# Four-layer graph network with attention and filter convolutions over 64 graphs

A Trainium2 kernel in raw Bass, and a series of changes to it. Each change is traced through the code, then its result is given.

The kernel pipelines 64 graphs through the engines, four graphs per loop trip, with ring buffers of four or two slots and counting semaphores that order producers and consumers. The layer results stay in SBUF, in `agg_all` and `x3_all`, for a last phase. That phase reuses the space of `Z` for `absz`, `expz`, `lnz`, `ssp`, `res` and `fin`, each with four slots, and treats the graphs as 16 items of `QUAD` graphs. In each period `a` to `f` are six consecutive items at six stages: TensorE multiplies, Scalar computes Abs, Exp, Ln and the final scaling, Vector forms `ssp`, `res` and the moments, Pool computes the reciprocal deviation, and Sync stores `fin`. A verdict over the inputs selects a slower general path through `engine.If`.

## The inputs

The reference program's inputs, by name, type and shape:

~~~text
x: float32 [64, 128, 128]
adj: float32 [64, 128, 128]
L0_gnn_W: float32 [128, 128]
L0_gnn_a: float32 [256]
L1_gnn_W: float32 [128, 128]
L1_gnn_a: float32 [256]
L2_gnn_W_l: float32 [128, 128]
L2_gnn_W_r: float32 [128, 128]
L2_gnn_w_attn: float32 [16]
L3_gnn_widths: float32 [20]
L3_gnn_offsets: float32 [20]
L3_gnn_w_in2f: float32 [128, 128]
L3_gnn_fw1: float32 [20, 128]
L3_gnn_fb1: float32 [128]
L3_gnn_fw2: float32 [128, 128]
L3_gnn_fb2: float32 [128]
L3_gnn_ow1: float32 [128, 128]
L3_gnn_ob1: float32 [128]
L3_gnn_ow2: float32 [128, 128]
L3_gnn_ob2: float32 [128]
~~~

## The kernel

This version passes the check below. Parts that the changes do not touch are left out, as marked.

~~~python
import math
from contextlib import ExitStack
import concourse.bass as bass
from concourse import mybir
FP32 = mybir.dt.float32
BF16 = mybir.dt.bfloat16
I32 = mybir.dt.int32
ALU = mybir.AluOpType
ACT = mybir.ActivationFunctionType
X = mybir.AxisListType.X
B = 64
N = 128
F = 128
H = 8
FH = F // H
R = 20
SLOPE = 0.2
EPS = 1e-5
LOG2 = math.log(2.0)
CUTOFF = 5.0
CUT0 = 1.0
CUT1 = 0.5 * (math.cos(math.pi / CUTOFF) + 1.0)
QUAD = 4
QUADS = B // QUAD
MASKED = 1.0e30
ROUNDER = 1.5 * 2.0 ** 23
RING = 4
STEPS = 8
LAST_STAGE = 4
X3_KEPT = 16 + 16 * B // 2
HE = FH + 1
TILES = 16
DVE_TILES = [9] * STEPS
ACT_TILES = [2, 1, 2, 1, 2, 1, 2, 1]
class Item:
    def __init__(self, turn, offset, body=RING, total=B):
        self.turn, self.offset, self.body, self.total = turn, offset, body, total
        self.static = isinstance(turn, int)
        self.slot4, self.slot2 = offset % 4, offset % 2
    def there(self):
        return not self.static or 0 <= self.body * self.turn + self.offset < self.total
    def count(self, per_item=1, plus=0):
        return (self.body * per_item) * self.turn + (per_item * self.offset + plus)
    def loads(self, slots=RING):
        return (16 * self.body // slots) * self.turn + 16 * (self.offset // slots + 1)
    def columns(self, width=F):
        start = (self.body * width) * self.turn + width * self.offset
        return slice(start, start + width) if self.static else bass.ds(start, width)
    def pick(self, array):
        if self.static:
            return array[self.body * self.turn + self.offset]
        return array[bass.ds(self.body * self.turn + self.offset, 1)].rearrange("a n f -> (a n) f")
class Chain:
    def __init__(self, semaphore, names, turns):
        self.semaphore, self.names, self.turns = semaphore, names.split(), turns
    def after(self, name, outer, turn=0):
        stages = len(self.names)
        index = 0 if name == "start" else self.names.index(name) + 1
        return (stages * self.turns + 1) * outer + stages * turn + (index + 1)
GRAPH_STAGES = """
# ... lines 61 to 70 left out
PAIR_STAGES = "added lrelu summed kept"
ROW_STAGES = """
    offset squares exponents rest radial hidden bias abs exp ln softplus ssp filter
    size cosine raised cut weighed messages kept"""
def wait(engine, semaphore, value, most=None):
    if isinstance(value, int):
        if value <= 0:
            return
        if most is not None:
            value = min(value, most)
    engine.wait_ge(semaphore, value)
def build(nc, x, adj, W0, a0, W1, a1, W_l, W_r, w_attn, widths, offsets, w_in2f, fw1, fb1, fw2, fb2,
          ow1, ob1, ow2, ob2, ident_in, heads_in, out):
    ctx = ExitStack()
    with ctx:
        def sb(name, shape, dt=FP32):
            return ctx.enter_context(nc.sbuf_tensor(name, shape, dt))
        def sem(name):
            return ctx.enter_context(nc.semaphore(name))
# ... lines 90 to 147 left out
        Z = sb("Z", [F, 2, 4, TILES, N])
# ... lines 149 to 166 left out
        bank = [ctx.enter_context(nc.psum_tensor(f"bank{i}", [128, 512], FP32)) for i in range(8)]
        X0, X1, X2, T = bank[0], bank[1], bank[2], bank[3]
        GL = bank[4:6]
        E = bank[6:8]
# ... lines 171 to 247 left out
        s_nm2 = sem("att2_done")
        s_act2 = sem("act2_done")
        s_sm2 = sem("sum2_done")
        s_st2 = sem("stats2")
        s_ag2 = sem("var2")
        s_ve2 = sem("var2_eps")
        s_rd2 = sem("rstd2")
        s_x3 = sem("x3_done")
        s_x3k = [sem(f"x3_kept{i}") for i in range(2)]
        s_x3T = sem("x3_adj_transposed")
        s_x3C = sem("x3_adj_copied")
        s_y3 = sem("y3_projected")
        s_y3C = sem("y3_copied")
        s_ag3 = sem("aggregated3")
        s_ys = sem("ysum_done")
        s_agC = sem("agg_kept")
        s_cst = sem("minus_half_set")
        s_bz = sem("out_hidden")
        s_bzb = sem("out_hidden_bias")
        s_ba = sem("out_abs")
        s_be = sem("out_exp")
        s_bl = sem("out_log")
        s_bmx = sem("out_ssp")
        s_bo = sem("out_projected")
        s_xr = sem("out_row_added")
        s_br = sem("out_residual")
        s_bs = sem("out_stats")
        s_bv = sem("out_var")
        s_bve = sem("out_var_eps")
        s_brd = sem("out_rstd")
        s_bnb = sem("out_shift")
        s_by = sem("out_normed")
        s_store = [sem(f"stored{i}") for i in range(4)]
        space = Z[:, :, :, :, :].rearrange("p a b c j -> p (a b c j)")
        def last(k):
            return space[:, k * 4 * QUAD * N:(k + 1) * 4 * QUAD * N].rearrange("p (a n) -> p a n", a=4)
        absz, expz, lnz, ssp, res, fin = (last(k) for k in range(6))
        mom = sb("mom", [N, 4, QUAD, 16])
        block = ctx.enter_context(nc.Block())
        def bcast(ap, shape):
            return ap.to_broadcast(shape)
        hidden = [X0, X1, GL[0], GL[1]]
        outs = [X2, T, E[0], E[1]]
        def in_last_phase(engine, period):
            for turn in range(2):
                for u in range(4):
                    period(turn, u)
            with engine.Fori(2, QUADS // 4) as turn:
                for u in range(4):
                    period(turn, u)
            for u in range(5):
                period(QUADS // 4, u)
        def fours_of(turn, u):
            return (Item(turn, u - k, 4, QUADS) for k in range(6))
        def last_phase_sync(sp):
            def period(turn, u):
                a, b, c, d, e, f = fours_of(turn, u)
                if f.there():
                    source = fin[:, f.slot4, :].rearrange("p (g f) -> p g f", g=QUAD)
                    if f.static:
                        first = QUAD * (4 * f.turn + f.offset)
                        to = out[first:first + QUAD]
                    else:
                        to = out[bass.ds(QUAD * 4 * f.turn + QUAD * f.offset, QUAD)]
                    wait(sp, s_by, f.count(plus=1))
                    sp.dma_start(to.rearrange("g n f -> n g f"), source).then_inc(s_store[f.slot4], 16)
            in_last_phase(sp, period)
            for k in range(4):
                sp.wait_ge(s_store[k], 16 + 16 * QUADS // 4)
        def last_phase_tensor(pe):
            mm = nc.tensor.matmul
            pe.wait_ge(s_agC, B)
            pe.wait_ge(s_e2, 2 * B)
            def period(turn, u):
                a, b, c, d, e, f = fours_of(turn, u)
                if a.there():
                    mm(hidden[a.slot4][:, :], ow1s[:, :], agg_all[:, a.columns(QUAD * N)], start=True, stop=True)\
                        .then_inc(s_bz, 1)
                if c.there():
                    wait(pe, s_bmx, c.count(plus=1))
                    for g in range(QUAD):
                        ins = mm(outs[c.slot4][:, g * F:(g + 1) * F], ssp[:, c.slot4, g * N:(g + 1) * N], ow2s[:, :],
                                 start=True, stop=True)
                    ins.then_inc(s_bo, 1)
            in_last_phase(pe, period)
        def last_phase_scalar(act):
            A = nc.scalar.activation
            nc.scalar.preload_act_table_set("natural_log_exp_and_others")
            def period(turn, u):
                a, b, c, d, e, f = fours_of(turn, u)
                def normed(groups):
                    for g in groups:
                        ins = A(fin[:, f.slot4, g * F:(g + 1) * F], res[:, f.slot4, g * F:(g + 1) * F], ACT.Identity,
                                scale=mom[:, f.slot4, g, 9:10], bias=mom[:, f.slot4, g, 10:11])
                    return ins
                if b.there():
                    wait(act, s_bz, b.count(plus=1))
                    wait(act, s_zu, B * STEPS)
                    A(absz[:, b.slot4, :], hidden[b.slot4][:, :], ACT.Abs, bias=vec[:, 6:7]).then_inc(s_ba, 1)
                if f.there():
                    wait(act, s_bnb, f.count(plus=1))
                    wait(act, s_store[f.slot4], f.loads(4))
                    normed((0,))
                if b.there():
                    wait(act, s_ba, b.count(plus=1))
                    A(expz[:, b.slot4, :], absz[:, b.slot4, :], ACT.Exp, scale=-1.0).then_inc(s_be, 1)
                if f.there():
                    normed((1,))
                if b.there():
                    wait(act, s_be, b.count(plus=1))
                    A(lnz[:, b.slot4, :], expz[:, b.slot4, :], ACT.Ln, bias=1.0).then_inc(s_bl, 1)
                if f.there():
                    normed((2, 3)).then_inc(s_by, 1)
            in_last_phase(act, period)
        def last_phase_vector(dve):
            V = nc.vector
            dve.wait_ge(s_x3k[0], X3_KEPT)
            dve.wait_ge(s_x3k[1], X3_KEPT)
            def period(turn, u):
                a, b, c, d, e, f = fours_of(turn, u)
                if c.there():
                    wait(dve, s_bl, c.count(plus=1))
                    V.scalar_tensor_tensor(ssp[:, c.slot4, :], hidden[c.slot4][:, :], vec[:, 8:9], lnz[:, c.slot4, :],
                                           ALU.max, ALU.add).then_inc(s_bmx, 1)
                if d.there():
                    wait(dve, s_bo, d.count(plus=1))
                    wait(dve, s_xr, d.count(plus=1))
                    wait(dve, s_by, d.count(plus=-3))
                    V.tensor_tensor(res[:, d.slot4, :], outs[d.slot4][:, :], x3_all[:, d.columns(QUAD * F)],
                                    ALU.add).then_inc(s_br, 1)
                    wait(dve, s_br, d.count(plus=1))
                    for g in range(QUAD):
                        ins = V.bn_stats(mom[:, d.slot4, g, 0:6], res[:, d.slot4, g * F:(g + 1) * F])
                    ins.then_inc(s_bs, 1)
                    wait(dve, s_bs, d.count(plus=1))
                if e.there():
                    wait(dve, s_brd, e.count(plus=1))
                    V.scalar_tensor_tensor(mom[:, e.slot4, :, 10], mom[:, e.slot4, :, 6], -1.0,
                                           mom[:, e.slot4, :, 9], ALU.mult, ALU.mult).then_inc(s_bnb, 1)
                if d.there():
                    for g in range(QUAD):
                        ins = V.bn_aggr(mom[:, d.slot4, g, 6:8], mom[:, d.slot4, g, 0:6])
                    ins.then_inc(s_bv, 1)
            in_last_phase(dve, period)
        def last_phase_pool(pool):
            G = nc.gpsimd
            pool.wait_ge(s_x3k[0], X3_KEPT)
            pool.wait_ge(s_x3k[1], X3_KEPT)
            def period(turn, u):
                a, b, c, d, e, f = fours_of(turn, u)
                if b.there():
                    kept = x3_all[:, b.columns(QUAD * F)].rearrange("p (g f) -> p g f", g=QUAD)
                    G.tensor_tensor(kept, kept, bcast(rowb[:, :].rearrange("p (k f) -> p k f", k=1), [N, QUAD, F]),
                                    ALU.add).then_inc(s_xr, 1)
                if d.there():
                    wait(pool, s_bv, d.count(plus=1))
                    G.tensor_tensor(mom[:, d.slot4, :, 8], mom[:, d.slot4, :, 7], epses[:, :], ALU.add)\
                        .then_inc(s_bve, 1)
                    wait(pool, s_bve, d.count(plus=1))
                    G.tensor_tensor(mom[:, d.slot4, :, 9], mom[:, d.slot4, :, 8], halves[:, :], ALU.pow)\
                        .then_inc(s_brd, 1)
            in_last_phase(pool, period)
        s_verdict = sem("verdict_parts")
        s_vsum = sem("verdict_summed")
        s_flag = sem("flag_ready")
        s_gx = sem("general_x_loaded")
        s_ga = sem("general_adj_loaded")
        s_gd = sem("general_rows_loaded")
# ... lines 416 to 420 left out
        def room(cols):
            used[0] += cols
            assert used[0] <= 2 * 4 * TILES * N
            return space[:, used[0] - cols:used[0]]
# ... lines 425 to 439 left out
        def four(ap):
            return ap.rearrange("p (q j) -> p q j", j=N)
        def general_sync(sp):
            every_row = adj.rearrange("g i j -> (g i) j")
            with sp.Fori(0, B) as g:
                sp.dma_start(g_x[0], x[bass.ds(g, 1)].rearrange("a n f -> (a n) f")).then_inc(s_gx, 16)
                sp.dma_start(g_adj, adj[bass.ds(g, 1)].rearrange("a n f -> (a n) f")).then_inc(s_ga, 16)
                with sp.Fori(0, N // 4) as i:
                    four_rows = every_row[bass.ds(N * g + 4 * i, 4)].rearrange("(a q) j -> a q j", a=1)
                    sp.wait_ge(rows3.semaphore, rows3.after("start", g, i))
                    sp.dma_start(four(g_d), four_rows.to_broadcast([N, 4, N])).then_inc(s_gd, 16)
                sp.wait_ge(graph.semaphore, graph.after("layer3", g))
                sp.dma_start(out[bass.ds(g, 1)].rearrange("a n f -> (a n) f"), g_x[4]).then_inc(s_gout, 16)
                sp.wait_ge(s_gout, 16 * g + 16)
                sp.sem_inc(graph.semaphore, 1)
        def general_tensor(pe):
            mm = nc.tensor.matmul
            turn = nc.tensor.transpose
            done = graph.semaphore
            with pe.Fori(0, B) as g:
# ... lines 460 to 483 left out
                with pe.Fori(0, N // 4) as i:
                    pe.wait_ge(pairs.semaphore, pairs.after("lrelu", g, i))
                    for k in range(4):
                        ins = mm(X1[:, k * H:(k + 1) * H], g_pairL[:, k * N:(k + 1) * N], g_sgn,
                                 start=True, stop=True)
                    ins.then_inc(pairs.semaphore, 1)
                pe.wait_ge(done, graph.after("pairs", g))
                for h in range(H):
                    ins = turn((X0, X1)[h // 4][:, h % 4 * N:(h % 4 + 1) * N],
                               g_e.rearrange("p (i h) -> p i h", h=H)[:, :, h], ident[:, :])
                ins.then_inc(done, 1)
                pe.wait_ge(done, graph.after("sums2", g))
                for h in range(H):
                    ins = turn((X0, X1)[h // 4][:, h % 4 * N:(h % 4 + 1) * N], g_e2[:, h * N:(h + 1) * N],
                               ident[:, :])
                ins.then_inc(done, 1)
                pe.wait_ge(done, graph.after("probsT2_kept", g))
                for h in range(H):
                    ins = mm(X2[:, h * FH:(h + 1) * FH], g_e[:, h * N:(h + 1) * N], g_grn[:, h * FH:(h + 1) * FH],
                             start=True, stop=True)
                ins.then_inc(done, 1)
                pe.wait_ge(done, graph.after("layer2", g))
                turn(X0[:, 0:N], g_x[3], ident[:, :]).then_inc(done, 1)
                pe.wait_ge(done, graph.after("turned3_kept", g))
                mm(X0[:, 0:N], win[:, :], g_xT, start=True, stop=True).then_inc(done, 1)
                with pe.Fori(0, N // 4) as i:
                    pe.wait_ge(rows3.semaphore, rows3.after("radial", g, i))
                    mm(X1[:, :], w1f[:, :], g_rad[0:R, :], start=True, stop=True).then_inc(rows3.semaphore, 1)
                    pe.wait_ge(rows3.semaphore, rows3.after("ssp", g, i))
                    mm(X2[:, :], w2f[:, :], g_w, start=True, stop=True).then_inc(rows3.semaphore, 1)
                pe.wait_ge(done, graph.after("rows", g))
# ... lines 515 to 518 left out
        def general_scalar(act):
            A = nc.scalar.activation
            done = graph.semaphore
            with act.Fori(0, B) as g:
                for layer in range(2):
# ... lines 524 to 527 left out
                    A(g_score, X0[:, 2 * F:2 * F + N], (ACT.Tanh, ACT.Identity)[layer], bias=g_h[:, F:F + 1])\
                        .then_inc(done, 1)
                    act.wait_ge(done, graph.after(f"max{layer}", g))
                    A(g_prob, g_masked, ACT.Exp, bias=g_small[:, 0:1], accum_out=g_small[:, 1:2]).then_inc(done, 1)
                    act.wait_ge(done, graph.after(f"probsT{layer}", g))
                    A(g_probT, X2[:, 0:N], ACT.Copy).then_inc(done, 1)
# ... lines 534 to 539 left out
                with act.Fori(0, N // 4) as i:
                    act.wait_ge(pairs.semaphore, pairs.after("summed", g, i))
                    A(g_e[:, bass.ds(4 * H * i, 4 * H)], X1[:, 0:4 * H], ACT.Copy).then_inc(pairs.semaphore, 1)
                act.wait_ge(done, graph.after("shifted2", g))
                A(g_e, g_e2, ACT.Exp).then_inc(done, 1)
# ... lines 545 to 551 left out
                with act.Fori(0, N // 4) as i:
                    act.wait_ge(rows3.semaphore, rows3.after("rest", g, i))
                    A(g_rad[0:R, :], g_dif[0:R, :], ACT.Exp).then_inc(rows3.semaphore, 1)
                    act.wait_ge(rows3.semaphore, rows3.after("bias", g, i))
                    A(g_y, g_z, ACT.Abs).then_inc(rows3.semaphore, 1)
                    act.wait_ge(rows3.semaphore, rows3.after("abs", g, i))
                    A(g_y, g_y, ACT.Exp, scale=-1.0).then_inc(rows3.semaphore, 1)
                    act.wait_ge(rows3.semaphore, rows3.after("exp", g, i))
                    A(g_y, g_y, ACT.Ln, bias=1.0).then_inc(rows3.semaphore, 1)
                    act.wait_ge(rows3.semaphore, rows3.after("filter", g, i))
                    A(g_turn, g_turn, ACT.Abs).then_inc(rows3.semaphore, 1)
                    act.wait_ge(rows3.semaphore, rows3.after("size", g, i))
                    A(g_turn, g_turn, ACT.Sin, scale=-2.0 * math.pi, bias=g_bias[:, 0:1]).then_inc(rows3.semaphore, 1)
                act.wait_ge(done, graph.after("bias3", g))
                A(g_mix, g_norm, ACT.Abs).then_inc(done, 1)
                act.wait_ge(done, graph.after("abs3", g))
                A(g_mix, g_mix, ACT.Exp, scale=-1.0).then_inc(done, 1)
                act.wait_ge(done, graph.after("exp3", g))
                A(g_mix, g_mix, ACT.Ln, bias=1.0).then_inc(done, 1)
        def general_pool(pool):
            G = nc.gpsimd
            done = graph.semaphore
            with pool.Fori(0, B) as g:
                for layer in range(4):
                    pool.wait_ge(done, graph.after(f"var{layer}", g))
                    G.tensor_tensor(g_small[:, 10:11], g_small[:, 9:10], epses[:, 0:1], ALU.add).then_inc(done, 1)
                    pool.wait_ge(done, graph.after(f"vareps{layer}", g))
                    G.tensor_tensor(g_small[:, 11:12], g_small[:, 10:11], halves[:, 0:1], ALU.pow).then_inc(done, 1)
        def general_vector(dve):
            V = nc.vector
            done = graph.semaphore
            def normalize(g, layer):
                dve.wait_ge(done, graph.after(f"added{layer}", g))
                V.bn_stats(g_small[:, 2:8], g_sum).then_inc(done, 1)
                dve.wait_ge(done, graph.after(f"moments{layer}", g))
                dve.sem_inc(done, 1)
                V.bn_aggr(g_small[:, 8:10], g_small[:, 2:8]).then_inc(done, 1)
                dve.wait_ge(done, graph.after(f"rstd{layer}", g))
                V.tensor_scalar(g_x[layer + 1], g_sum, g_small[:, 8:9], g_small[:, 11:12],
                                ALU.subtract, ALU.mult).then_inc(done, 1)
# ... lines 592 to 596 left out
            with dve.Fori(0, B) as g:
# ... lines 598 to 601 left out
                for layer in range(2):
# ... lines 603 to 611 left out
                    else:
                        V.scalar_tensor_tensor(g_masked, g_score, SLOPE, g_score, ALU.mult, ALU.max)\
                            .then_inc(done, 1)
                        dve.wait_ge(done, graph.after("lrelu1", g))
                    V.tensor_reduce(g_small[:, 0:1], g_masked, X, ALU.max, negate=True).then_inc(done, 1)
                    dve.wait_ge(done, graph.after(f"attended{layer}", g))
                    V.tensor_reduce(g_small[:, 13:14], g_adjT, X, ALU.add)
# ... lines 619 to 629 left out
                    else:
# ... lines 631 to 633 left out
                        dve.wait_ge(done, graph.after("mixed1", g))
                        V.scalar_tensor_tensor(g_act, g_mix, SLOPE, g_mix, ALU.mult, ALU.max).then_inc(done, 1)
                        dve.wait_ge(done, graph.after("act1", g))
                        V.tensor_tensor(g_sum, g_act, g_x[1], ALU.add).then_inc(done, 1)
                    normalize(g, layer)
                dve.wait_ge(done, graph.after("projected2_kept", g))
                dve.sem_inc(pairs.semaphore, 1)
                with dve.Fori(0, N // 4) as i:
                    dve.wait_ge(pairs.semaphore, pairs.after("start", g, i))
# ... lines 643 to 659 left out
                V.tensor_scalar(g_mix, g_none, -1.0, 1.0, ALU.mult, ALU.add)
                V.tensor_reduce(g_small[:, 16:16 + H], four(g_e), X, ALU.max, negate=True).then_inc(done, 1)
                dve.wait_ge(done, graph.after("max2", g))
                V.tensor_tensor(four(g_e2), four(g_e),
# ... lines 664 to 677 left out
                dve.wait_ge(done, graph.after("norm2", g))
                V.scalar_tensor_tensor(g_act, g_norm, SLOPE, g_norm, ALU.mult, ALU.max).then_inc(done, 1)
                dve.wait_ge(done, graph.after("act2", g))
                V.tensor_tensor(g_sum, g_act, g_x[2], ALU.add).then_inc(done, 1)
                normalize(g, 2)
                dve.wait_ge(done, graph.after("projected3_kept", g))
                dve.sem_inc(rows3.semaphore, 1)
                with dve.Fori(0, N // 4) as i:
                    step = rows3.semaphore
# ... lines 687 to 690 left out
                    V.tensor_scalar(g_cut, g_d, CUTOFF, None, ALU.is_lt).then_inc(step, 1)
                    dve.wait_ge(step, rows3.after("offset", g, i))
                    V.tensor_tensor(g_dif[0:R, :], g_dif[0:R, :], g_dif[0:R, :], ALU.mult)
                    V.tensor_scalar(g_whole, g_turn, ROUNDER, None, ALU.add).then_inc(step, 1)
# ... lines 695 to 698 left out
                    V.tensor_tensor(g_turn, g_turn, g_whole, ALU.subtract).then_inc(step, 1)
                    dve.wait_ge(step, rows3.after("hidden", g, i))
                    V.tensor_scalar(g_z, X1[:, :], vec[:, 4:5], None, ALU.add).then_inc(step, 1)
                    dve.wait_ge(step, rows3.after("ln", g, i))
                    V.scalar_tensor_tensor(g_z, g_z, 0.0, g_y, ALU.max, ALU.add).then_inc(step, 1)
                    dve.wait_ge(step, rows3.after("softplus", g, i))
                    V.tensor_scalar(g_w, g_z, -LOG2, None, ALU.add).then_inc(step, 1)
# ... lines 706 to 709 left out
                    dve.wait_ge(step, rows3.after("cut", g, i))
                    V.scalar_tensor_tensor(g_z, X2[:, :], vec[:, 5:6], g_cut, ALU.add, ALU.mult).then_inc(step, 1)
                    dve.wait_ge(step, rows3.after("weighed", g, i))
                    V.tensor_tensor(four(g_y), four(g_z), bcast(g_yT.rearrange("p (a j) -> p a j", a=1), [F, 4, N]),
                                    ALU.mult).then_inc(step, 1)
                    dve.wait_ge(step, rows3.after("messages", g, i))
                    V.tensor_reduce(g_agg[:, bass.ds(4 * i, 4)], four(g_y), X, ALU.add).then_inc(step, 1)
                dve.wait_ge(rows3.semaphore, rows3.after("kept", g, N // 4 - 1))
                dve.sem_inc(done, 1)
                dve.wait_ge(done, graph.after("hidden3", g))
                V.tensor_scalar(g_norm, X0[:, 0:N], vec[:, 6:7], None, ALU.add).then_inc(done, 1)
                dve.wait_ge(done, graph.after("ln3", g))
                V.scalar_tensor_tensor(g_act, g_norm, 0.0, g_mix, ALU.max, ALU.add).then_inc(done, 1)
                dve.wait_ge(done, graph.after("output3", g))
                V.tensor_tensor(g_sum, X2[:, 0:F], g_x[3], ALU.add).then_inc(done, 1)
                normalize(g, 3)
        def find_verdict(dve):
            V = nc.vector
            dve.wait_ge(s_ck2, B)
            dve.wait_ge(s_lc, B)
            dve.wait_ge(s_xaC, B)
            V.tensor_reduce(verdict[:, 0:1], chk_all[:, :], X, ALU.max)
            V.tensor_reduce(verdict[:, 1:2], sum_all[:, :], X, ALU.min)
            V.tensor_reduce(verdict[:, 2:3], deg_all[:, :], X, ALU.min).then_inc(s_verdict, 1)
            dve.wait_ge(s_verdict, 1)
            V.tensor_scalar(verdict[:, 3:4], verdict[:, 0:1], 0.0, None, ALU.is_gt)
            V.tensor_scalar(verdict[:, 4:6], verdict[:, 1:3], 0.0, None, ALU.is_le).then_inc(s_verdict, 1)
            dve.wait_ge(s_vsum, 1)
            V.tensor_reduce(verdict[0:1, 6:7], X0[0:1, 0:3], X, ALU.add).then_inc(s_verdict, 1)
            dve.wait_ge(s_verdict, 3)
            V.tensor_copy(flag[:, :], verdict[0:1, 6:7]).then_inc(s_flag, 1)
        def sum_verdict(pe):
            pe.wait_ge(s_verdict, 2)
            nc.tensor.matmul(X0[0:1, 0:3], ones[:, 0:1], verdict[:, 3:6], start=True, stop=True).then_inc(s_vsum, 1)
        def where_needed(engine, general):
            engine.wait_ge(s_flag, 1)
            count = engine.value_load(flag[0:1, 0:1])
            with engine.If(count > 0):
                general(engine)
        LOADS = 0
        weights = [(ident[:, :], ident_in), (heads[:, :], heads_in), (w0x[:, 0:F], W0), (w1x[:, 0:F], W1),
                   (raw[:, 0, :], W_l), (raw[:, 1, :], W_r), (win[:, :], w_in2f), (w1f[:, :], fw1),
                   (w2f[:, :], fw2), (ow1s[:, :], ow1), (ow2s[:, :], ow2),
                   (vec[:, 0:1], a0.rearrange("(f k) -> f k", k=1)[0:F]),
                   (vec[:, 1:2], a0.rearrange("(f k) -> f k", k=1)[F:2 * F]),
                   (vec[:, 2:3], a1.rearrange("(f k) -> f k", k=1)[0:F]),
                   (vec[:, 3:4], a1.rearrange("(f k) -> f k", k=1)[F:2 * F]),
                   (vec[:, 4:5], fb1.rearrange("(f k) -> f k", k=1)),
                   (vec[:, 5:6], fb2.rearrange("(f k) -> f k", k=1)),
                   (vec[:, 6:7], ob1.rearrange("(f k) -> f k", k=1)),
                   (radial[:, 0:1], widths.rearrange("(f k) -> f k", k=1)),
                   (radial[:, 1:2], offsets.rearrange("(f k) -> f k", k=1)),
                   (brow[:, 1, :], ob2.rearrange("(k f) -> k f", k=1))]
        weights += [(vec[FH * h:FH * (h + 1), 7:8], w_attn.rearrange("(f k) -> f k", k=1)) for h in range(H)]
        LOADS = len(weights)
        def load_first(sp, g):
            wait(sp, s_sm0, g.count(plus=-3), B)
            sp.dma_start(xin[:, g.slot4, :], g.pick(x)).then_inc(s_x[g.slot4], 16)
            wait(sp, s_ck, g.count(plus=-3), B)
            wait(sp, s_xaT, g.count(plus=-3), B)
            sp.dma_start(adj_a[:, g.slot4, :], g.pick(adj)).then_inc(s_aa[g.slot4], 16)
        @block.sync
        def _(sp):
            for to, source in weights:
                sp.dma_start(to, source).then_inc(s_w, 16)
            for k in range(2):
                sp.sem_inc(s_x3k[k], 16)
            for k in range(4):
                sp.sem_inc(s_store[k], 16)
            sp.sem_inc(s_x3T, 1)
            def period(fours, u):
                g = Item(fours, u)
                if g.there():
                    load_first(sp, g)
                g = Item(fours, u - 1)
                if g.there():
                    wait(sp, s_x3T, g.count(plus=-2))
                    sp.dma_start(adj_b[:, g.slot4, :], g.pick(adj)).then_inc(s_ab[g.slot4], 16)
                g = Item(fours, u - 4)
                if g.there():
                    wait(sp, s_x3, g.count(plus=1))
                    sp.dma_start(x3_all[:, g.columns()], x3[:, g.slot2, :]).then_inc(s_x3k[g.slot2], 16)
            for u in range(RING):
                period(0, u)
            with sp.Fori(1, B // RING) as fours:
                for u in range(RING):
                    period(fours, u)
# ... lines 797 to 803 left out
        def _(pe):
            mm = nc.tensor.matmul
            pe.wait_ge(s_w, 16 * LOADS)
            nc.tensor.transpose(X0[:, 0:F], w0x[:, 0:F], ident[:, :])
            nc.tensor.transpose(X0[:, F:2 * F], w1x[:, 0:F], ident[:, :]).then_inc(s_wT, 1)
            pe.wait_ge(s_wTC, 1)
            mm(X1[:, 0:2], raw[:, 2, :], vec[:, 0:2], start=True, stop=True)
            mm(X1[:, 2:4], raw[:, 3, :], vec[:, 2:4], start=True, stop=True).then_inc(s_wa, 1)
            pe.wait_ge(s_scl, 1)
            nc.tensor.transpose(X2[:, 0:F], raw[:, 4, :], ident[:, :])
# ... lines 814 to 848 left out
            def transpose_probs(g, half):
                wait(pe, s_e2, g.count(2, half + 1))
                wait(pe, s_pC, g.count(2, half))
                for q in range(4):
                    last = nc.tensor.transpose(T[:, q * N:(q + 1) * N], prob2[:, half, q, :], ident[:, :])
                last.then_inc(s_pT, 1)
            def period(fours, u):
                a, b, c, d, e = (Item(fours, u - k) for k in range(5))
                if a.there():
                    pe.wait_ge(s_x[a.slot4], a.loads())
                    pe.wait_ge(s_aa[a.slot4], a.loads())
                    wait(pe, s_grx, a.count(plus=-1))
                    nc.tensor.transpose(X0[:, 0:N], xin[:, a.slot4, :], ident[:, :])
                    nc.tensor.transpose(X0[:, N:2 * N], adj_a[:, a.slot4, :], ident[:, :]).then_inc(s_xaT, 1)
                if e.there():
                    wait(pe, s_x3, e.count(plus=1))
                    pe.wait_ge(s_ab[e.slot4], e.loads())
                    wait(pe, s_mx1, e.count(plus=4), B)
                    nc.tensor.transpose(X2[:, 0:N], x3[:, e.slot2, :], ident[:, :])
# ... lines 868 to 946 left out
        def _(act):
            A = nc.scalar.activation
            nc.scalar.preload_act_table_set("natural_log_exp_and_others")
            act.wait_ge(s_w, 16 * LOADS)
            act.wait_ge(s_rade, 1)
            A(radial[:, 6:8], radial[:, 4:6], ACT.Exp).then_inc(s_rad, 1)
            act.wait_ge(s_hidb, 1)
            A(filt[:, 2:4], filt[:, 0:2], ACT.Abs).then_inc(s_soft, 1)
            act.wait_ge(s_soft, 1)
            A(filt[:, 2:4], filt[:, 2:4], ACT.Exp, scale=-1.0).then_inc(s_soft, 1)
            act.wait_ge(s_soft, 2)
            A(filt[:, 4:6], filt[:, 2:4], ACT.Ln, bias=1.0).then_inc(s_soft, 1)
            act.wait_ge(s_ready, 1)
            nc.scalar.preload_act_table_set("exp_and_others")
            def tiles(g, step):
                half, t = step // 4, step % 4
                wait(act, s_zu, g.count(STEPS, step + 1 - STEPS))
                for k in range(DVE_TILES[step], DVE_TILES[step] + ACT_TILES[step]):
                    i = 8 * k + step
                    A(Z[:, half, t, k, :], gl[:, g.slot2, :], ACT.Relu, bias=gr[:, g.slot2, i:i + 1])
            def finish_tiles(g, step):
                half, t = step // 4, step % 4
                first = DVE_TILES[step] + ACT_TILES[step]
                wait(act, s_zp, g.count(STEPS, step + 1))
                A(Z[:, half, t, first:TILES, :], Z[:, half, t, first:TILES, :], ACT.Relu).then_inc(s_za, 1)
            def exps(g, half):
                wait(act, s_mx2, g.count(2, half + 1))
                wait(act, s_pT, g.count(2, half - 1))
                for q in range(4):
                    ins = A(prob2[:, half, q, :], E[half][:, q * N:(q + 1) * N], ACT.Exp,
                            bias=negmax[:, g.slot2, half * 4 + q:half * 4 + q + 1])
                ins.then_inc(s_e2, 1)
            def copy_probs(g, half):
                wait(act, s_pT, g.count(2, half + 1))
                wait(act, s_at2, g.count())
                A(pT[:, :, :, half, :].rearrange("p c q k -> p q c k"),
                  T[:, :].rearrange("p (q c k) -> p q c k", q=4, c=4), ACT.Copy).then_inc(s_pC, 1)
            def period(fours, u):
# ... lines 985 to 999 left out
                if b.there():
                    wait(act, s_d1, b.count(plus=1))
                    A(prob1[:, b.slot2, :], dif1[:, b.slot2, :], ACT.Exp, scale=1.0 - SLOPE,
                      bias=small[:, b.slot2, 23:24]).then_inc(s_e1, 1)
                if e.there():
                    wait(act, s_x3T, e.count(plus=2))
# ... lines 1006 to 1012 left out
                if a.there():
                    wait(act, s_h0, a.count(plus=1))
                    A(tanh0[:, a.slot2, :], X0[:, 256:384], ACT.Tanh,
                      bias=h0[:, a.slot2, F + 1:F + 2]).then_inc(s_th, 1)
                if b.there():
                    wait(act, s_at1, b.count(plus=1))
# ... lines 1019 to 1028 left out
                if e.there():
                    wait(act, s_ag3, e.count(plus=1))
                    A(ysum[:, e.slot2, :], X2[:, 256:257], ACT.Copy, scale=filt[:, 8:9]).then_inc(s_ys, 1)
                if d.there():
                    exps(d, 1)
# ... lines 1034 to 1036 left out
                if e.there():
                    wait(act, s_ys, e.count(plus=1))
                    A(agg_all[:, e.columns()], X2[:, 128:256], ACT.Identity, scale=filt[:, 9:10],
                      bias=ysum[:, e.slot2, :]).then_inc(s_agC, 1)
                if d.there():
                    copy_probs(d, 1)
# ... lines 1043 to 1062 left out
                if a.there():
                    wait(act, s_h1, a.count(plus=1))
                    A(relu1[:, a.slot2, :], X1[:, 256:384], ACT.Relu,
                      bias=h1[:, a.slot2, F + 1:F + 2]).then_inc(s_u1, 1)
                if b.there():
                    wait(act, s_p2, b.count(plus=1))
# ... lines 1069 to 1096 left out
        def _(dve):
            V = nc.vector
# ... lines 1099 to 1169 left out
            def tiles(g, step):
                half, t = step // 4, step % 4
                count = DVE_TILES[step]
                wait(dve, s_zu, g.count(STEPS, step + 1 - STEPS))
                minus_gr = ngr[:, g.slot2, :].rearrange("p (i s) -> p i s", s=8)[:, 0:count, step:step + 1]
                V.tensor_tensor(Z[:, half, t, 0:count, :],
                                bcast(GL[g.slot2][:, 0:N].rearrange("p (a j) -> p a j", a=1), [F, count, N]),
                                bcast(minus_gr, [F, count, N]), ALU.max).then_inc(s_zv, 1)
            def moments(g, data, at, s_data, s_stats):
                wait(dve, s_data, g.count(plus=1))
                V.bn_stats(small[:, g.slot2, at:at + 6], data).then_inc(s_stats, 1)
            def variance(g, at, s_var):
                V.bn_aggr(small[:, g.slot2, at + 6:at + 8], small[:, g.slot2, at:at + 6]).then_inc(s_var, 1)
# ... lines 1183 to 1302 left out
        def _(pool):
            G = nc.gpsimd
# ... lines 1305 to 1307 left out
            def tiles(g, step):
                half, t = step // 4, step % 4
                first = DVE_TILES[step] + ACT_TILES[step]
                wait(pool, s_zu, g.count(STEPS, step + 1 - STEPS))
                minus_gr = ngr[:, g.slot2, :].rearrange("p (i s) -> p i s", s=8)[:, first:TILES, step:step + 1]
                G.tensor_tensor(Z[:, half, t, first:TILES, :], bcast(gl[:, g.slot2:g.slot2 + 1, :], [F, TILES - first, N]),
                                bcast(minus_gr, [F, TILES - first, N]), ALU.subtract).then_inc(s_zp, 1)
            def rstd(g, at, s_var, s_eps, s_rstd):
                wait(pool, s_var, g.count(plus=1))
                G.tensor_tensor(small[:, g.slot2, at + 8:at + 9], small[:, g.slot2, at + 7:at + 8], epses[:, 0:1],
                                ALU.add).then_inc(s_eps, 1)
                wait(pool, s_eps, g.count(plus=1))
                G.tensor_tensor(small[:, g.slot2, at + 9:at + 10], small[:, g.slot2, at + 8:at + 9], halves[:, 0:1],
                                ALU.pow).then_inc(s_rstd, 1)
            def period(fours, u):
                a, b, c, d, e = (Item(fours, u - k) for k in range(5))
                on = c.there()
                if on:
                    wait(pool, s_gl, c.count(plus=1))
                    wait(pool, s_ngr, c.count(plus=1))
                    for step in range(4):
                        tiles(c, step)
                if c.there():
                    pool.wait_ge(s_ab[c.slot4], c.loads())
                    wait(pool, s_sc, c.count(2, -2))
                if a.there():
                    wait(pool, s_e0, a.count(plus=1))
                    wait(pool, s_at0, a.count(plus=-1))
                    G.tensor_tensor(prob0[:, a.slot2, :], exp0[:, a.slot2, :], xa[:, a.slot2, N:2 * N], ALU.mult)\
                        .then_inc(s_pr0, 1)
                if c.there():
                    G.tensor_scalar(maskb[:, c.slot2, :], adj_b[:, c.slot4, :], MASKED, -MASKED, ALU.mult, ALU.add)\
                        .then_inc(s_mb, 1)
                if b.there():
                    rstd(b, 32, s_ag1, s_ve1, s_rd1)
                if on:
                    tiles(c, 4)
                if a.there():
                    rstd(a, 0, s_ag0, s_ve0, s_rd0)
                if on:
                    tiles(c, 5)
                    tiles(c, 6)
                if d.there():
                    rstd(d, 48, s_ag2, s_ve2, s_rd2)
                if on:
                    tiles(c, 7)
# ... lines 1354 to 1362 left out
_INS = ["x", "adj", "L0_gnn_W", "L0_gnn_a", "L1_gnn_W", "L1_gnn_a", "L2_gnn_W_l", "L2_gnn_W_r", "L2_gnn_w_attn",
        "L3_gnn_widths", "L3_gnn_offsets", "L3_gnn_w_in2f", "L3_gnn_fw1", "L3_gnn_fb1", "L3_gnn_fw2", "L3_gnn_fb2",
        "L3_gnn_ow1", "L3_gnn_ob1", "L3_gnn_ow2", "L3_gnn_ob2"]
def kernel(**inputs):
# ... lines 1367 to 1376 left out
    for name, a in arrays.items():
        args.append(nc.dram_tensor(name, a.shape, _mybir.dt.from_np(a.dtype), kind="ExternalInput").ap())
    out = nc.dram_tensor("out_dram", (B, N, F), FP32, kind="ExternalOutput").ap()
# ... lines 1380 to 1383 left out
~~~

## The check

Each version is built for the chip and then run in the instruction-level simulator with its race detector on. The run must end, and the outputs must be finite and agree with the reference within bounds. A version can fail by a data race (a PSUM bank conflict among them), a semaphore race, a deadlock, NaN or inf, wrong values, a read of memory that it has not written, or a refusal by the build. The simulator fills memory that was never written with NaN and refuses most reads of bytes that still belong to an earlier tile.

## Change 1, to the kernel above

~~~diff
--- before.py
+++ after.py
@@ -313,7 +313,7 @@
                     sp.dma_start(to.rearrange("g n f -> n g f"), source).then_inc(s_store[f.slot4], 16)
             in_last_phase(sp, period)
             for k in range(4):
-                sp.wait_ge(s_store[k], 16 + 16 * QUADS // 4)
+                sp.wait_ge(s_store[k], 16 * QUADS // 4)
         def last_phase_tensor(pe):
             mm = nc.tensor.matmul
             pe.wait_ge(s_agC, B)
@@ -346,7 +346,7 @@
                     A(absz[:, b.slot4, :], hidden[b.slot4][:, :], ACT.Abs, bias=vec[:, 6:7]).then_inc(s_ba, 1)
                 if f.there():
                     wait(act, s_bnb, f.count(plus=1))
-                    wait(act, s_store[f.slot4], f.loads(4))
+                    wait(act, s_store[f.slot4], f.loads(4) - 16)
                     normed((0,))
                 if b.there():
                     wait(act, s_ba, b.count(plus=1))
@@ -365,10 +365,6 @@
             dve.wait_ge(s_x3k[1], X3_KEPT)
             def period(turn, u):
                 a, b, c, d, e, f = fours_of(turn, u)
-                if c.there():
-                    wait(dve, s_bl, c.count(plus=1))
-                    V.scalar_tensor_tensor(ssp[:, c.slot4, :], hidden[c.slot4][:, :], vec[:, 8:9], lnz[:, c.slot4, :],
-                                           ALU.max, ALU.add).then_inc(s_bmx, 1)
                 if d.there():
                     wait(dve, s_bo, d.count(plus=1))
                     wait(dve, s_xr, d.count(plus=1))
@@ -384,6 +380,10 @@
                     wait(dve, s_brd, e.count(plus=1))
                     V.scalar_tensor_tensor(mom[:, e.slot4, :, 10], mom[:, e.slot4, :, 6], -1.0,
                                            mom[:, e.slot4, :, 9], ALU.mult, ALU.mult).then_inc(s_bnb, 1)
+                if c.there():
+                    wait(dve, s_bl, c.count(plus=1))
+                    V.scalar_tensor_tensor(ssp[:, c.slot4, :], hidden[c.slot4][:, :], vec[:, 8:9], lnz[:, c.slot4, :],
+                                           ALU.max, ALU.add).then_inc(s_bmx, 1)
                 if d.there():
                     for g in range(QUAD):
                         ins = V.bn_aggr(mom[:, d.slot4, g, 6:8], mom[:, d.slot4, g, 0:6])
@@ -774,8 +774,6 @@
                 sp.dma_start(to, source).then_inc(s_w, 16)
             for k in range(2):
                 sp.sem_inc(s_x3k[k], 16)
-            for k in range(4):
-                sp.sem_inc(s_store[k], 16)
             sp.sem_inc(s_x3T, 1)
             def period(fours, u):
                 g = Item(fours, u)
~~~

The change removes the initial increment of 16 on each `s_store` semaphore, lowers both kinds of wait on them by 16, and moves the `ssp` instruction later in the Vector period. Two things are to be checked: whether each lowered `s_store` wait still covers the last store that reads the same `fin` slot, and whether the order of the `s_bo`, `s_brd` and `s_bl` waits lets every engine advance.

`then_inc(s_store[f.slot4], 16)` runs for 16 items, four per slot, so without the initial increment a slot counts 16 per finished store. `f.loads(4) - 16` equals 16·(f // 4), and f // 4 stores of that slot precede item f: items 0 to 3 ask for 0, item 4 for 16, item 12 for 48. A slot never has two stores in flight, because `wait(sp, s_by, f.count(plus=1))` holds the next until `normed` has refilled the slot. The final 64 is four stores. Each lowered wait covers the last reader of its slot.

In Vector period p, `d`, `e` and `c` are items p-3, p-4 and p-2. `s_bo` for p-3 needs the `ssp` of Vector period p-1. `s_brd` for p-4 needs the `bn_aggr` that closes period p-1, then two Pool instructions. `s_bl` for p-2 comes from Scalar period p-1, whose `normed` of item p-6 needs `s_bnb` from Vector period p-2. The `s_by` count needs Scalar period p-2, fed by Vector period p-3. Each of these waits rests on earlier Vector periods, so all engines advance.

Verdict: it passes the check.

Result: the version passed the check.

## Change 2, on top of change 1

~~~diff
--- before.py
+++ after.py
@@ -368,7 +368,6 @@
                 if d.there():
                     wait(dve, s_bo, d.count(plus=1))
                     wait(dve, s_xr, d.count(plus=1))
-                    wait(dve, s_by, d.count(plus=-3))
                     V.tensor_tensor(res[:, d.slot4, :], outs[d.slot4][:, :], x3_all[:, d.columns(QUAD * F)],
                                     ALU.add).then_inc(s_br, 1)
                     wait(dve, s_br, d.count(plus=1))
~~~

The change removes the Vector engine's wait on `s_by` before the addition that writes `res`. Two things are to be checked: whether the remaining waits order each write of a `res` slot after all `normed` reads of the item four earlier, and whether columns 9 and 10 of a `mom` slot are rewritten only after those same `normed` instructions have read them.

Vector writes `res` for item d in period d+3. The old content of that slot, item d-4, is read by `normed` in Scalar period d+1, where `f` is d-4 and `b` is d. That period issues `normed((0,))`, `normed((1,))`, then the `ACT.Ln` with `then_inc(s_bl, 1)`, and only then `normed((2, 3)).then_inc(s_by, 1)`.

Of the waits left, `s_bo` reaching d+1 follows the `ssp` of item d, which followed `s_bl` reaching d+1: the Ln of item d. `s_xr` counts Pool additions that wait on no Scalar result of that period. With d = 4, Scalar period 5 raises `s_bl` to 5 and then reads columns 256 to 511 of `res` slot 0 for item 0. Vector period 7 overwrites all 512 columns, and no wait covers those last two reads.

For `mom`, column 9 of item j, up to item 14, is written after `bn_aggr` of period j+3, which follows `s_bl` reaching j+2. That Ln is in Scalar period j+2, behind the `normed` of j-4 in period j+1, and the Trainium skill's PSUM page calls ScalarE's queue strict FIFO. Column 10 follows `s_brd`. So `mom` is ordered for these items and `res` is raced. Period 18 has no item `c`, so for item 15 `mom` is left open in the same way as `res`, but the period 7 write of `res` is met first.

Verdict: it fails with a data race.

Result: the version failed with a data race.

~~~text
RaceCondition: Single-core race (core 0)
WRITE(Z) without proper synchronization with prior op READ(Z) which is Activation instruction #3222, but this WRITE is only synchronized with Activation instructions through #3221.
Prior Instruction I-2743 : ACT Activation out=[dt.float32@Z_set+10496:[[16384, 128], [1, 128]]] in=[dt.float32@Z_set+8448:[[16384, 128], [1, 128]], dt.float32@mom_set+42:[[256, 128], [1, 1]], dt.float32@mom_set+41:[[256, 128], [1, 1]], 0] func=ActivationFunctionType.Identity 
Current Instruction I-3907 : DVE TensorTensor wait:S[out_row_added]>=5 out=[dt.float32@Z_set+8192:[[16384, 128], [1, 512]]] in=[dt.float32@bank2_set:[[512, 128], [1, 512]], dt.float32@x3_all_set+2048:[[8192, 128], [1, 512]]] op=AluOpType.add  update:S[out_residual]++1
~~~

## Change 3, on top of change 1

~~~diff
--- before.py
+++ after.py
@@ -368,7 +368,6 @@
                 if d.there():
                     wait(dve, s_bo, d.count(plus=1))
                     wait(dve, s_xr, d.count(plus=1))
-                    wait(dve, s_by, d.count(plus=-3))
                     V.tensor_tensor(res[:, d.slot4, :], outs[d.slot4][:, :], x3_all[:, d.columns(QUAD * F)],
                                     ALU.add).then_inc(s_br, 1)
                     wait(dve, s_br, d.count(plus=1))
@@ -774,6 +773,8 @@
                 sp.dma_start(to, source).then_inc(s_w, 16)
             for k in range(2):
                 sp.sem_inc(s_x3k[k], 16)
+            for k in range(4):
+                sp.sem_inc(s_store[k], 16)
             sp.sem_inc(s_x3T, 1)
             def period(fours, u):
                 g = Item(fours, u)
~~~

The change removes the Vector engine's `s_by` wait before the write of `res` and adds an initial increment of 16 to each `s_store` semaphore. Two things are to be checked: whether the remaining waits order each `res` write after the `normed` reads of that slot's earlier item, and whether the `s_store` thresholds, counted with the increment, still cover every store from `fin`.

Item 4 reuses `res` slot 0 of item 0. Scalar handles item 0 as `f` in period 5, where `b` is item 4; it raises `s_bl` to 5 with the `ACT.Ln` of item 4 and afterwards issues `normed((2, 3))`, which reads groups 2 and 3 of the slot. Vector consumes `s_bl` 5 for `ssp` in period 6. In period 7 it waits for `s_bo` 5, which rests on that `ssp`, and for `s_xr` 5, a Pool count, then writes all four groups of slot 0. Its knowledge of Scalar ends at the Ln, one step before the two reads, so the write is unordered against them.

The `s_store` counts now start at 16 while the thresholds are `f.loads(4) - 16` and `16 * QUADS // 4`. Item 4 asks for 16, which is there before any store, so `fin` slot 0 can be rewritten under the store of item 0; the final 64 is met by 16 plus three stores of four. That is a second fault. It comes later: item 4's `normed` needs `s_bnb` 5, raised in Vector period 8, after the period 7 write. The `res` race is met first.

Verdict: it fails with a data race.

Result: the version failed with a data race.

~~~text
RaceCondition: Single-core race (core 0)
WRITE(Z) without proper synchronization with prior op READ(Z) which is Activation instruction #3222, but this WRITE is only synchronized with Activation instructions through #3221.
Prior Instruction I-2747 : ACT Activation out=[dt.float32@Z_set+10496:[[16384, 128], [1, 128]]] in=[dt.float32@Z_set+8448:[[16384, 128], [1, 128]], dt.float32@mom_set+42:[[256, 128], [1, 1]], dt.float32@mom_set+41:[[256, 128], [1, 1]], 0] func=ActivationFunctionType.Identity 
Current Instruction I-3911 : DVE TensorTensor wait:S[out_row_added]>=5 out=[dt.float32@Z_set+8192:[[16384, 128], [1, 512]]] in=[dt.float32@bank2_set:[[512, 128], [1, 512]], dt.float32@x3_all_set+2048:[[8192, 128], [1, 512]]] op=AluOpType.add  update:S[out_residual]++1
~~~

## Change 4, on top of change 1

~~~diff
--- before.py
+++ after.py
@@ -295,22 +295,22 @@
             with engine.Fori(2, QUADS // 4) as turn:
                 for u in range(4):
                     period(turn, u)
-            for u in range(5):
+            for u in range(4):
                 period(QUADS // 4, u)
         def fours_of(turn, u):
-            return (Item(turn, u - k, 4, QUADS) for k in range(6))
+            return (Item(turn, u - k, 4, QUADS) for k in range(5))
         def last_phase_sync(sp):
             def period(turn, u):
-                a, b, c, d, e, f = fours_of(turn, u)
-                if f.there():
-                    source = fin[:, f.slot4, :].rearrange("p (g f) -> p g f", g=QUAD)
-                    if f.static:
-                        first = QUAD * (4 * f.turn + f.offset)
+                a, b, c, d, e = fours_of(turn, u)
+                if e.there():
+                    source = fin[:, e.slot4, :].rearrange("p (g f) -> p g f", g=QUAD)
+                    if e.static:
+                        first = QUAD * (4 * e.turn + e.offset)
                         to = out[first:first + QUAD]
                     else:
-                        to = out[bass.ds(QUAD * 4 * f.turn + QUAD * f.offset, QUAD)]
-                    wait(sp, s_by, f.count(plus=1))
-                    sp.dma_start(to.rearrange("g n f -> n g f"), source).then_inc(s_store[f.slot4], 16)
+                        to = out[bass.ds(QUAD * 4 * e.turn + QUAD * e.offset, QUAD)]
+                    wait(sp, s_by, e.count(plus=1))
+                    sp.dma_start(to.rearrange("g n f -> n g f"), source).then_inc(s_store[e.slot4], 16)
             in_last_phase(sp, period)
             for k in range(4):
                 sp.wait_ge(s_store[k], 16 * QUADS // 4)
@@ -319,7 +319,7 @@
             pe.wait_ge(s_agC, B)
             pe.wait_ge(s_e2, 2 * B)
             def period(turn, u):
-                a, b, c, d, e, f = fours_of(turn, u)
+                a, b, c, d, e = fours_of(turn, u)
                 if a.there():
                     mm(hidden[a.slot4][:, :], ow1s[:, :], agg_all[:, a.columns(QUAD * N)], start=True, stop=True)\
                         .then_inc(s_bz, 1)
@@ -334,29 +334,29 @@
             A = nc.scalar.activation
             nc.scalar.preload_act_table_set("natural_log_exp_and_others")
             def period(turn, u):
-                a, b, c, d, e, f = fours_of(turn, u)
+                a, b, c, d, e = fours_of(turn, u)
                 def normed(groups):
                     for g in groups:
-                        ins = A(fin[:, f.slot4, g * F:(g + 1) * F], res[:, f.slot4, g * F:(g + 1) * F], ACT.Identity,
-                                scale=mom[:, f.slot4, g, 9:10], bias=mom[:, f.slot4, g, 10:11])
+                        ins = A(fin[:, e.slot4, g * F:(g + 1) * F], res[:, e.slot4, g * F:(g + 1) * F], ACT.Identity,
+                                scale=mom[:, e.slot4, g, 9:10], bias=mom[:, e.slot4, g, 10:11])
                     return ins
                 if b.there():
                     wait(act, s_bz, b.count(plus=1))
                     wait(act, s_zu, B * STEPS)
                     A(absz[:, b.slot4, :], hidden[b.slot4][:, :], ACT.Abs, bias=vec[:, 6:7]).then_inc(s_ba, 1)
-                if f.there():
-                    wait(act, s_bnb, f.count(plus=1))
-                    wait(act, s_store[f.slot4], f.loads(4) - 16)
+                if e.there():
+                    wait(act, s_bnb, e.count(plus=1))
+                    wait(act, s_store[e.slot4], e.loads(4) - 16)
                     normed((0,))
                 if b.there():
                     wait(act, s_ba, b.count(plus=1))
                     A(expz[:, b.slot4, :], absz[:, b.slot4, :], ACT.Exp, scale=-1.0).then_inc(s_be, 1)
-                if f.there():
+                if e.there():
                     normed((1,))
                 if b.there():
                     wait(act, s_be, b.count(plus=1))
                     A(lnz[:, b.slot4, :], expz[:, b.slot4, :], ACT.Ln, bias=1.0).then_inc(s_bl, 1)
-                if f.there():
+                if e.there():
                     normed((2, 3)).then_inc(s_by, 1)
             in_last_phase(act, period)
         def last_phase_vector(dve):
@@ -364,11 +364,14 @@
             dve.wait_ge(s_x3k[0], X3_KEPT)
             dve.wait_ge(s_x3k[1], X3_KEPT)
             def period(turn, u):
-                a, b, c, d, e, f = fours_of(turn, u)
+                a, b, c, d, e = fours_of(turn, u)
+                if e.there():
+                    wait(dve, s_brd, e.count(plus=1))
+                    V.scalar_tensor_tensor(mom[:, e.slot4, :, 10], mom[:, e.slot4, :, 6], -1.0,
+                                           mom[:, e.slot4, :, 9], ALU.mult, ALU.mult).then_inc(s_bnb, 1)
                 if d.there():
                     wait(dve, s_bo, d.count(plus=1))
                     wait(dve, s_xr, d.count(plus=1))
-                    wait(dve, s_by, d.count(plus=-3))
                     V.tensor_tensor(res[:, d.slot4, :], outs[d.slot4][:, :], x3_all[:, d.columns(QUAD * F)],
                                     ALU.add).then_inc(s_br, 1)
                     wait(dve, s_br, d.count(plus=1))
@@ -376,10 +379,6 @@
                         ins = V.bn_stats(mom[:, d.slot4, g, 0:6], res[:, d.slot4, g * F:(g + 1) * F])
                     ins.then_inc(s_bs, 1)
                     wait(dve, s_bs, d.count(plus=1))
-                if e.there():
-                    wait(dve, s_brd, e.count(plus=1))
-                    V.scalar_tensor_tensor(mom[:, e.slot4, :, 10], mom[:, e.slot4, :, 6], -1.0,
-                                           mom[:, e.slot4, :, 9], ALU.mult, ALU.mult).then_inc(s_bnb, 1)
                 if c.there():
                     wait(dve, s_bl, c.count(plus=1))
                     V.scalar_tensor_tensor(ssp[:, c.slot4, :], hidden[c.slot4][:, :], vec[:, 8:9], lnz[:, c.slot4, :],
@@ -394,7 +393,7 @@
             pool.wait_ge(s_x3k[0], X3_KEPT)
             pool.wait_ge(s_x3k[1], X3_KEPT)
             def period(turn, u):
-                a, b, c, d, e, f = fours_of(turn, u)
+                a, b, c, d, e = fours_of(turn, u)
                 if b.there():
                     kept = x3_all[:, b.columns(QUAD * F)].rearrange("p (g f) -> p g f", g=QUAD)
                     G.tensor_tensor(kept, kept, bcast(rowb[:, :].rearrange("p (k f) -> p k f", k=1), [N, QUAD, F]),
~~~

The change shortens the last phase from six stages to five, moves the shift into `mom` column 10 to the start of the Vector period, and drops the `s_by` wait before `res`. Two things are to be checked: whether the remaining waits order each `res` write after the `normed` reads of the item four earlier, and whether the `s_brd` and `s_bnb` waits can always be met.

`normed` now works on `e`, so Scalar period p handles item p-4 and the reads of item d-4 fall in Scalar period d. Vector writes `res` for item d in period d+3, having passed `wait(dve, s_bl, c.count(plus=1))` with value d+1 in period d+2. That count comes from the `ACT.Ln` of item d in Scalar period d+1, behind everything of period d, `normed((2, 3))` included. The Trainium skill's PSUM page states that ScalarE's queue is strict FIFO and that an attached increment fires on completion. For d = 4: reads in period 4, Ln in period 5, write in period 7. The slot is free when it is written, and columns 9 and 10 of `mom` for item d, written later still, rest on the same wait.

`bn_aggr` of item e closes Vector period e+3, Pool turns it into `s_brd` in its period e+3, and Vector period e+4 opens with that wait. The shift then raises `s_bnb` for Scalar period e+4. Vector's later `s_bl` wait in period p needs Scalar period p-1, whose `s_bnb` was raised at the start of Vector period p-1. No wait closes a circle, and periods 0 to 19 carry `e` through item 15.

Verdict: it passes the check.

Result: the version passed the check.

## Change 5, on top of change 4

~~~diff
--- before.py
+++ after.py
@@ -372,6 +372,7 @@
                 if d.there():
                     wait(dve, s_bo, d.count(plus=1))
                     wait(dve, s_xr, d.count(plus=1))
+                    wait(dve, s_by, d.count(plus=-3))
                     V.tensor_tensor(res[:, d.slot4, :], outs[d.slot4][:, :], x3_all[:, d.columns(QUAD * F)],
                                     ALU.add).then_inc(s_br, 1)
                     wait(dve, s_br, d.count(plus=1))
~~~

The change adds a Vector-engine wait on `s_by` before the addition that writes `res` in the five-stage last phase. Two things are to be checked: whether the Scalar engine can bring `s_by` to `d.count(plus=-3)` without needing anything the Vector engine issues after that wait, and whether that count covers every `normed` read of the `res` slot being rewritten.

The added wait stands in Vector period d+3 and asks `s_by` for d-3. Scalar raises `s_by` once per item, so that count means items 0 to d-4, and item d-4 is `e` in Scalar period d. Its `normed` needs `s_bnb` at d-3, raised by the shift that opens Vector period d, three periods before the new wait. The store it waits for is that of item d-8, normalized in Scalar period d-4. Vector has moreover passed `s_bl` at d+1 in period d+2, an Ln of Scalar period d+1 that queues behind period d. Nothing issued after the new wait is needed to meet it. For d up to 3 the value is at most 0 and `wait` returns.

The slot being rewritten was last read for item d-4 by four `normed` instructions. `s_by` is attached to the last, for group 3, and groups 0 to 2 are issued before it on the queue that the Trainium skill's PSUM page calls strict FIFO. For d = 4 the count is 1, reached after group 3 of item 0. The count therefore covers every read, and the addition writes a slot that is free.

Verdict: it passes the check.

Result: the version passed the check.
